# A change to a kernel

A Trainium2 kernel in raw Bass. Each change is traced through the code before it is run; then its result is given, and at the end why.

## The inputs

From the reference program:

~~~python
kernel_name = 'mk_xattn_seq_d4_seqx_r8_c7be42'
~~~

The reference program's inputs, by name, type and shape:

~~~text
x: float32 [32, 128, 128]
ctx_1024: float32 [32, 128, 128]
itok_BxS2_4_31999: int32 [32, 128]
ctxb_2048x64: float32 [32, 128, 64]
mask_BxS2_bf1: bool [32, 128]
mask_BxS_ik0: int32 [32, 128]
L0_xattn_sa_wq: float32 [128, 1024]
L0_xattn_sa_bq: float32 [1024]
L0_xattn_sa_wk: float32 [128, 1024]
L0_xattn_sa_bk: float32 [1024]
L0_xattn_sa_wv: float32 [128, 1024]
L0_xattn_sa_bv: float32 [1024]
L0_xattn_sa_wo: float32 [1024, 128]
L0_xattn_sa_bo: float32 [128]
L0_xattn_ca_wq: float32 [128, 1024]
L0_xattn_ca_bq: float32 [1024]
L0_xattn_ca_wk: float32 [128, 1024]
L0_xattn_ca_bk: float32 [1024]
L0_xattn_ca_wv: float32 [128, 1024]
L0_xattn_ca_bv: float32 [1024]
L0_xattn_ca_wo: float32 [1024, 128]
L0_xattn_ca_bo: float32 [128]
L0_xattn_ffn_w1: float32 [128, 512]
L0_xattn_ffn_b1: float32 [512]
L0_xattn_ffn_w2: float32 [512, 128]
L0_xattn_ffn_b2: float32 [128]
L0_xattn_ln1_g: float32 [128]
L0_xattn_ln1_b: float32 [128]
L0_xattn_ln2_g: float32 [128]
L0_xattn_ln2_b: float32 [128]
L0_xattn_ln3_g: float32 [128]
L0_xattn_ln3_b: float32 [128]
L1_xattn_Wq: float32 [128, 128]
L1_xattn_bq: float32 [128]
L1_xattn_Wk: float32 [128, 128]
L1_xattn_bk: float32 [128]
L1_xattn_Wv: float32 [128, 128]
L1_xattn_bv: float32 [128]
L2_xattn_e_wq: float32 [128, 128]
L2_xattn_e_wk: float32 [128, 128]
L2_xattn_e_wv: float32 [128, 128]
L2_xattn_e_wm: float32 [128, 128]
L2_xattn_e_w1: float32 [128, 256]
L2_xattn_e_w2: float32 [256, 128]
L2_xattn_e_g1: float32 [128]
L2_xattn_e_b1: float32 [128]
L2_xattn_e_g2: float32 [128]
L2_xattn_e_b2: float32 [128]
L2_xattn_d_wq0: float32 [128, 128]
L2_xattn_d_wk0: float32 [128, 128]
L2_xattn_d_wv0: float32 [128, 128]
L2_xattn_d_wm0: float32 [128, 128]
L2_xattn_d_wq1: float32 [128, 128]
L2_xattn_d_wk1: float32 [128, 128]
L2_xattn_d_wv1: float32 [128, 128]
L2_xattn_d_wm1: float32 [128, 128]
L2_xattn_d_w1: float32 [128, 256]
L2_xattn_d_w2: float32 [256, 128]
L2_xattn_d_g0: float32 [128]
L2_xattn_d_b0: float32 [128]
L2_xattn_d_g1: float32 [128]
L2_xattn_d_b1: float32 [128]
L2_xattn_d_g2: float32 [128]
L2_xattn_d_b2: float32 [128]
L3_xattn_A: float32 [64, 64]
L3_xattn_Bmat: float32 [128, 64]
L3_xattn_Cmat: float32 [64, 128]
L3_xattn_W_in: float32 [128, 128]
L3_xattn_b_in: float32 [128]
L3_xattn_W_qkv: float32 [384, 128]
L3_xattn_b_qkv: float32 [384]
L3_xattn_W_o: float32 [128, 128]
L3_xattn_b_o: float32 [128]
L3_xattn_W_prog: float32 [128, 64]
L3_xattn_b_prog: float32 [128]
L3_xattn_g1: float32 [128]
L3_xattn_beta1: float32 [128]
L3_xattn_g2: float32 [128]
L3_xattn_beta2: float32 [128]
~~~

## The kernel

This version passes the check below. Parts that the changes do not touch are left out, as marked.

~~~python
from contextlib import ExitStack
import numpy as np
import concourse.bass as bass
from concourse import mybir
F32 = mybir.dt.float32
BF16 = mybir.dt.bfloat16
I32 = mybir.dt.int32
U8 = mybir.dt.uint8
ALU = mybir.AluOpType
ACT = mybir.ActivationFunctionType
AX = mybir.AxisListType
B, T, E = 32, 128, 128
G = 4
GROUPS = B // G
GT = G * T
# ... lines 16 to 18 left out
H2, D2 = 8, 16
H3, D3 = 8, 16
FC0 = 4
FC2 = 2
NS = 64
# ... lines 24 to 62 left out
class Stream:
    def __init__(self, fills):
        self.order = [name for name, _, _ in fills]
        self.fill = {name: n + 1 for n, name in enumerate(self.order)}
        self.bank = {name: bank for name, bank, _ in fills}
        self.by = {name: by for name, _, by in fills}
        self.total = {"A": 0, "D": 0}
        self.rank = {}
        for name, _, by in fills:
            self.total[by] += 1
            self.rank[name] = self.total[by]
        self.fills = len(fills)
        self.before, last = {}, {}
        for name, bank, _ in fills:
            self.before[name] = last.get(bank)
            last[bank] = name
def main_fills():
    order, n = [], 0
    for item in (x for step in MAIN_STEPS for x in step if x[1] not in NO_FILL):
        tag, kind = item[:2]
# ... lines 83 to 92 left out
        if kind in ("v", "y", "n"):
            by = "D"
        elif kind in ("k", "o") or tag in ("ffn", "in"):
            by = "AD"[item[-1] % 2]
        else:
# ... lines 98 to 114 stand in the diff
        order += [((blk, "q"), 5, "D"), ((blk, "k"), 6, "D"), ((blk, "v"), 7, "A"),
                  ((blk, "kv", 0), 5, "D"), ((blk, "kv", 1), 6, "D"),
                  ((blk, "o", 0), 7, "D"), ((blk, "o", 1), 5, "D"), ((blk, "ot"), 6, "A"),
                  ((blk, "y"), 7, "D"), ((blk, "n"), 5, "D")]
# ... lines 119 to 121 left out
    order += [(("b3", "y"), 5, "D"), (("x3", "y"), 7, "D"), (("b3", "n"), 6, "D"), (("x3", "n"), 5, "D"),
              (("l3", "q"), 6, "D"), (("l3", "k"), 7, "A"), (("l3", "v"), 5, "A")]
    attention("l3")
    order += [(("l3", "ot"), 5, "A"), (("l3", "x"), 6, "D"), (("z3", "y"), 7, "D"), (("z3", "n"), 5, "D"),
# ... lines 126 to 131 stand in the diff
COLUMNS = ("L0_xattn_sa_bo", "L0_xattn_ca_bo", "L0_xattn_ffn_b2", "L0_xattn_sa_bq", "L0_xattn_sa_bk",
           "L0_xattn_ca_bq", "L0_xattn_ca_bk", "L0_xattn_ffn_b1")
VECTORS = ("L0_xattn_ln1_g", "L0_xattn_ln1_b", "L0_xattn_ln2_g", "L0_xattn_ln2_b", "L0_xattn_ln3_g",
           "L0_xattn_ln3_b", "L1_xattn_bq", "L1_xattn_bk", "L2_xattn_e_g1", "L2_xattn_e_b1",
# ... lines 136 to 166 left out
FINAL_GROUPS = [(n, 4) for n in range(0, FINAL_BLOCKS - 4, 4)] + [(FINAL_BLOCKS - 4, 3), (FINAL_BLOCKS - 1, 1)]
# ... lines 168 to 182 left out
def build_program(nc, I, out):
    with ExitStack() as ctx:
# ... lines 185 to 192 left out
        head16 = sb("head16", [128, 8])
# ... lines 194 to 206 left out
        w_l2f1 = {b: sb(f"w_l2f1_{b}", [128, FC2 * 128]) for b in ("en", "d1")}
        w_l2f2 = {b: sb(f"w_l2f2_{b}", [128, FC2, E]) for b in ("en", "d1")}
        turned = sb("turned", [128, len(TURNED), 128])
        w_b = sb("w_b", [128, 2 * NS])
# ... lines 211 to 213 left out
        qkvb = cols["L3_xattn_b_qkv"]
# ... lines 215 to 246 left out
        x_side = sb("x_side", [128, GT])
        c_side = sb("c_side", [128, GT])
        qT = sb("qT", [128, GT])
        attend = qT
        kx = sb("kx", [128, 4, GT])
        l1v = sb("l1v", [128, G, H1, D1 + 1])
        l2v = sb("l2v", [128, G, 129])
        l3v = sb("l3v", [128, G, H3, D3 + 1])
        x1T = sb("x1T", [128, GT])
        x_bias = sb("x_bias", [128, GT])
        encT = sb("encT", [128, GT])
        c2T = encT
        s_max = sb("s_max", [128, 2, 4])
        s_probs = sb("s_probs", [128, 2, 512])
        s_probsT = sb("s_probsT", [128, 2, 512])
        s_inv = sb("s_inv", [128, 2, 16])
        l2z = sb("l2z", [128, 2, 2 * H2])
        tok = sb("tok", [128, GT])
        tokT = kx[:, 3, :]
        k0, neg_q = s_probsT[:, 0, :], s_probsT[:, 1, :]
# ... lines 267 to 270 left out
        neg = [kx[:, 0, :], kx[:, 1, :]]
        expn = [kx[:, 2, :], kx[:, 3, :]]
        fin_rows = headsT
        l2h = kx[:, 0:2, :]
        l3b, l3x = encT[:, :], s_probsT[:, 1, :]
        zT = kx[:, 0, :]
# ... lines 277 to 290 left out
        consts_ready = sem("consts_ready")
        setup_filled = sem("setup_filled")
# ... lines 293 to 305 stand in the diff
        exp_ready = sem("exp_ready")
        residual_ready = sem("residual_ready")
# ... lines 308 to 314 left out
        def v1(name):
# ... lines 316 to 321 stand in the diff
            by = st.by[name]
            eng.wait_ge(emptied[st, by], i.at(st.total[by], st.rank[name]))
        def head_of(item, h):
            c, b0 = item[2] // 2, 2 * (item[2] % 2)
            part = slice(64 * h, 64 * h + 64)
            return (headsT[part, c, b0 * T:(b0 + 2) * T].rearrange("p (b q) -> p b q", b=2),
                    bank(MAIN, item)[part, :].rearrange("p (b h q) -> p b h q", b=2, h=2)[:, :, h, :])
        def wait_all_emptied(eng, i, st, names):
            last = {}
            for name in names:
                by = st.by[name]
                last[by] = max(last.get(by, 0), st.rank[name])
            for by, rank in last.items():
                eng.wait_ge(emptied[st, by], i.at(st.total[by], rank))
# ... lines 336 to 342 left out
        def _(sp):
            def load(s, n, dst, src):
                sp.dma_start(dst, src).then_inc(s, 16)
                n[0] += 16
            def load_inputs(g):
                for dst, name in ((x_in, "x"), (c_in, "ctx_1024")):
                    sp.dma_start(dst[:, :, :], I[name][g * G:g * G + G, :, :].rearrange("g t e -> t g e")).then_inc(group_in, 16)
# ... lines 350 to 399 left out
        def _(pool):
# ... lines 401 to 431 left out
            def root(i, st, tag, slot):
                tags = MAIN_LN if st is MAIN else SIDE_LN
                pool.wait_ge(stats_ready[st], i.at(len(tags), tags.index(tag) + 1))
                P.tensor_tensor(rstd[:, slot, :], var_eps[:, slot, :], minus_half[:, :], ALU.pow).then_inc(rstd_ready[st], 1)
            def main(i):
                kept = {("in", 0): ("a", "sa_bo"), ("ln1", "n"): ("b", "ca_bo"), ("ln2", "n"): ("a", "ffn_b2")}
                for step in MAIN_STEPS:
                    for item in step:
                        if item[1] == "y":
                            root(i, MAIN, item[0], 0)
                        if item in kept:
                            x, bias = kept[item]
                            wait_emptied(pool, i, MAIN, item)
                            carry_wait(5 + [*kept].index(item))
                            P.tensor_scalar(main_residual[:, :], xT[x][:, :], v1("L0_xattn_" + bias), None,
# ... lines 447 to 452 stand in the diff
                pool.wait_ge(handed, i.at(1, 1))
# ... lines 454 to 460 stand in the diff
                P.tensor_tensor(qT[:, :], neg_q, attend[:, :], ALU.mult).then_inc(queries_ready, 1)
# ... lines 462 to 464 left out
                for _ in range(SMALL["l1"][0] * G + 2):
                    yield
# ... lines 467 to 496 stand in the diff
                yield
                yield
                for _ in range(SMALL["l3"][0] * G + 2):
# ... lines 500 to 506 stand in the diff
                yield
# ... lines 508 to 510 left out
        def _(pe):
            mm = nc.tensor.matmul
# ... lines 513 to 515 left out
            def turn4(st, name, src):
                for b in range(G):
                    last = nc.tensor.transpose(bank(st, name)[:, b * 128:b * 128 + 128], src(b), ident[:, :])
                last.then_inc(filled[st], 1)
            def one(st, name, lhs, rhs):
                mm(bank(st, name)[0:lhs.shape[-1], :], lhs, rhs, start=True, stop=True).then_inc(filled[st], 1)
            def sums(st, tag, terms):
                for b in range(G):
                    dst = bank(st, (tag, "y"))[:, b * 128:b * 128 + 128]
                    todo = list(terms(b))
                    for n, (l, r) in enumerate(todo):
                        last = mm(dst, l, r, start=(n == 0), stop=(n == len(todo) - 1))
                last.then_inc(filled[st], 1)
            def norm_turn(i, st, tag, slot):
                wait_emptied(pe, i, st, (tag, "y"))
                turn4(st, (tag, "n"), lambda b: normed[slot][:, b, :])
            def token(x, b):
                return x[:, b * T:b * T + T]
# ... lines 534 to 566 left out
            def outputs(i, item):
# ... lines 568 to 575 left out
                last.then_inc(filled[MAIN], 1)
            def main(i):
                for step in MAIN_STEPS:
                    for item in step:
                        tag, kind = item[:2]
                        if tag == "in":
                            if kind == 0:
                                pe.wait_ge(group_in, i.at(48, 48))
# ... lines 584 to 587 left out
                        elif kind in ("q", "k", "v"):
                            if item == ("sa", "v", 0, 0):
                                pe.wait_ge(masks_taken, i.at(1, 1))
# ... lines 591 to 597 left out
                        elif kind == "y":
                            pe.wait_ge(main_residual_ready, i.at(3, MAIN_LN.index(tag) + 1))
# ... lines 600 to 608 left out
                        elif kind == "n":
                            before_filling(i, item, (tag, "y"))
                            turn4(MAIN, item, lambda b: main_normed[:, b, :])
                            if tag == "ln3":
# ... lines 613 to 756 stand in the diff
                pe.wait_ge(loaded_rest, n_rest[0])
                for k, (n, r, c, r0) in enumerate(TURNED):
                    last = nc.tensor.transpose(ps[0:c, 5 + k // 4, (k % 4) * 128:(k % 4) * 128 + r],
                                               kx[0:r, k // 4, (k % 4) * 128:(k % 4) * 128 + c], ident[0:r, 0:r])
# ... lines 761 to 769 left out
                mm(ps[:, 7, 0:1], wT("L3_xattn_W_o"), qkvb[:, 2:3], start=True, stop=True).then_inc(setup_filled, 1)
# ... lines 771 to 775 left out
            def scan_step(k):
                if k > 1:
                    pe.wait_ge(scan_silu, k - 1)
                mm(ps[:, k % 2, 0:B], aT, scan_in[:, k - 1, :], start=True, stop=True).then_inc(scan_mm, 1)
# ... lines 780 to 811 left out
        def _(act):
            A = nc.scalar.activation
            act.wait_ge(setup_step, SETUP_FIRST)
            def take(i, st, name, dst, fn, view=None, width=512, **kw):
                wait_filled(act, i, st, name)
                s = bank(st, name)[:, 0:width]
                A(dst, view(s) if view else s, fn, **kw).then_inc(emptied[st, "A"], 1)
            def exps(i, st, tag, before, u, src_max, dst, sums=None):
                act.wait_ge(max_ready[st], i.at(2 * UNITS if st is MAIN else SMALL_UNITS, before + u + 1))
                for h in range(4):
                    last = A(dst[:, u % dst.shape[1], h * 128:h * 128 + 128], bank(st, (tag, "s", u))[:, h * 128:h * 128 + 128],
                             ACT.Exp, bias=src_max[:, u % 2, h:h + 1], scale=1.0,
                             **({} if sums is None else {"accum_out": sums[:, u % 3, h:h + 1]}))
                last.then_inc(emptied[st, "A"], 1)
            def main(i):
                for step in MAIN_STEPS:
                    for item in step:
# ... lines 829 to 836 left out
                        elif kind == "q":
                            c = item[2]
                            take(i, MAIN, item, queries[:, c % 2, :], ACT.Identity,
                                 bias=scaled_bq[tag][:, c:c + 1], scale=D0 ** -0.5)
                        elif kind == "k":
                            c = item[2]
                            wait_filled(act, i, MAIN, item)
                            for h in range(2):
                                rows_of = slice(64 * h, 64 * h + 64)
                                last = A(keys[rows_of, c % 2, h, :], bank(MAIN, item)[rows_of, :], ACT.Identity,
                                         bias=cols[f"L0_xattn_{tag}_bk"][rows_of, c:c + 1], scale=1.0)
                            last.then_inc(emptied[MAIN, "A"], 1)
                        elif kind == "s":
                            exps(i, MAIN, tag, 0 if tag == "sa" else UNITS, item[2], neg_max, probs, prob_sums)
                        elif kind == "o":
                            wait_filled(act, i, MAIN, item)
                            for h in range(2):
                                dst, src = head_of(item, h)
                                last = A(dst, src, ACT.Copy)
                            last.then_inc(emptied[MAIN, "A"], 1)
                        elif kind == "t":
# ... lines 858 to 876 stand in the diff
                for _ in range(IDLE):
                    yield
                yield from attention_small(i, "l1", 0)
                for n, blk in enumerate(("en", "d0", "d1")):
# ... lines 881 to 898 stand in the diff
                        yield
                yield
# ... lines 901 to 918 stand in the diff
            for k in range(1, T):
                act.wait_ge(scan_mm, k)
                A(states[:, k, :], ps[0:NS, k % 2, 0:B], ACT.Silu).then_inc(scan_silu, 1)
        @block.vector
        def _(dve):
# ... lines 924 to 926 left out
            def link(i, s, ins):
                count[s] += 1
                ins.then_inc(s, 1)
                dve.wait_ge(s, i.at(each[s], count[s]))
# ... lines 931 to 961 left out
            def take(i, st, name, fn):
                wait_filled(dve, i, st, name)
                fn(bank(st, name)).then_inc(emptied[st, "D"], 1)
            def maxes(i, st, tag, u, dst):
                wait_filled(dve, i, st, (tag, "s", u))
                V.tensor_reduce(dst[:, u % 2, :], bank(st, (tag, "s", u)).rearrange(
                    "p (h k) -> p h k", h=4), AX.X, ALU.max, negate=True).then_inc(max_ready[st], 1)
            def moments(i, st, tag, slot, step):
                wait_filled(dve, i, st, (tag, "y"))
                for b in range(G):
                    last = V.bn_stats(stats[:, slot, b, :], bank(st, (tag, "y"))[:, b * 128:b * 128 + 128])
                link(i, step, last)
                V.memset(scratch[:, 0:1], 0.0)
                for b in range(G):
                    last = V.bn_aggr(meanvar[:, slot, b, :], stats[:, slot, b, :])
                link(i, step, last)
                V.tensor_scalar(var_eps[:, slot, :].unsqueeze(2), meanvar[:, slot, :, 1:2], 1e-12 if st is MAIN else 1e-5,
                                None, ALU.add).then_inc(stats_ready[st], 1)
            def normalise(i, st, tag, slot):
                tags = MAIN_LN if st is MAIN else SIDE_LN
                dve.wait_ge(rstd_ready[st], i.at(len(tags), tags.index(tag) + 1))
                for b in range(G):
                    last = V.tensor_scalar(normed[slot][:, b, :], bank(st, (tag, "y"))[:, b * 128:b * 128 + 128],
                                           meanvar[:, slot, b, 0:1], rstd[:, slot, b:b + 1], ALU.subtract, ALU.mult)
                last.then_inc(emptied[st, "D"], 1)
            def gain(i, st, tag, dst):
                g, b = (v1(n) for n in GB[tag])
                if tag in RESIDUALS:
                    dve.wait_ge(residual_ready, i.at(len(RESIDUALS), RESIDUALS.index(tag) + 1))
                    take(i, st, (tag, "n"), lambda s: V.scalar_tensor_tensor(
                        out=dst, in0=s, scalar=g, in1=residual[:, :], op0=ALU.mult, op1=ALU.add))
                else:
                    take(i, st, (tag, "n"), lambda s: V.tensor_scalar(dst, s, g, b, ALU.mult, ALU.add))
# ... lines 995 to 1018 left out
            def main(i):
                count[main_step] = 0
                make_masks(i)
                for step in MAIN_STEPS:
                    for item in step:
# ... lines 1024 to 1037 left out
                        elif kind == "k":
# ... lines 1039 to 1044 left out
                            last.then_inc(emptied[MAIN, "D"], 1)
# ... lines 1046 to 1053 left out
                        elif kind == "o":
                            wait_filled(dve, i, MAIN, item)
                            for h in range(2):
                                dst, src = head_of(item, h)
                                last = V.tensor_copy(dst, src)
                            last.then_inc(emptied[MAIN, "D"], 1)
# ... lines 1060 to 1067 left out
            def hand_over(i):
                wait_emptied(dve, i, MAIN, ("ln3", "n"))
                V.tensor_scalar(x_side[:, :], xT["b"][:, :], 1.0, None, ALU.mult)
                V.tensor_scalar(c_side[:, :], cT[:, :], 1.0, None, ALU.mult)
# ... lines 1072 to 1084 stand in the diff
                                               s_inv[:, b % 2, 0:n].unsqueeze(2).broadcast_to([128, n, d]), ALU.mult)
# ... lines 1086 to 1104 stand in the diff
                yield
                for _ in range(IDLE):
                    yield
                yield from attention_small(i, "l1")
# ... lines 1109 to 1181 stand in the diff
                    return slice(i.g * n, i.g * n + n)
# ... lines 1183 to 1189 stand in the diff
                yield
            interleave(main(once), setup_side(), [1] * SETUP_STEPS)
# ... lines 1192 to 1217 left out
~~~

## The check

Each version is built for the chip and then run in the instruction-level simulator with its race detector on. The run must end, and the outputs must be finite and agree with the reference within bounds. A version can fail by a data race, a semaphore race, a deadlock, NaN or inf, wrong values, a read of memory that it has not written, or a refusal by the build. The simulator fills memory that was never written with NaN and refuses most reads of bytes that still belong to an earlier tile.

## Change 1, to the kernel above

~~~diff
--- before.py
+++ after.py
@@ -98,17 +98,19 @@
             by = "A"
         order.append((item, bank, by))
     return order
-def side_fills():
+def side_fills(spare=()):
     order = []
+    def bank_of(kind, n):
+        return spare[kind] if spare and n % 2 else {"s": 5, "t": 6, "o": 7}[kind]
     def attention(tag):
         per = SMALL[tag][0]
         for u in range(per * G + 2):
             if u >= 2 and (u - 1) % per == 0:
-                order.append(((tag, "o", (u - 2) // per), 7, "D"))
+                order.append(((tag, "o", (u - 2) // per), bank_of("o", (u - 2) // per), "D"))
             if 1 <= u <= per * G:
-                order.append(((tag, "t", u - 1), 6, "AD"[u % 2]))
+                order.append(((tag, "t", u - 1), bank_of("t", u - 1), "AD"[u % 2]))
             if u < per * G:
-                order.append(((tag, "s", u), 5, "A"))
+                order.append(((tag, "s", u), bank_of("s", u), "A"))
     order += [(("l1", "q"), 5, "D"), (("l1", "k"), 6, "A"), (("l1", "v"), 7, "D")]
     attention("l1")
     for blk in ("en", "d0", "d1"):
@@ -126,6 +128,7 @@
               (("l3", "z"), 6, "A"), (("l3", "u"), 7, "D")]
     return order
 MAIN, SIDE = Stream(main_fills()), Stream(side_fills())
+LAST = Stream(side_fills({"s": 0, "t": 1, "o": 2}))
 MAIN_LN = ("ln1", "ln2", "ln3")
 SIDE_LN = ("en", "enf", "d0", "d1", "d1f", "b3", "x3", "z3")
 RESIDUALS = ("en", "enf", "d0", "d1", "d1f")
@@ -293,13 +296,17 @@
         setup_emptied = sem("setup_emptied")
         setup_step = sem("setup_step")
         filled = {MAIN: sem("filled_main"), SIDE: sem("filled_side")}
+        filled[LAST] = filled[SIDE]
         emptied = {(MAIN, "A"): sem("emptied_main_scalar"), (MAIN, "D"): sem("emptied_main_vector"),
                    (SIDE, "A"): sem("emptied_side_scalar"), (SIDE, "D"): sem("emptied_side_vector")}
+        emptied.update({(LAST, by): emptied[SIDE, by] for by in "AD"})
         main_step, side_step = sem("main_step"), sem("side_step")
         max_ready = {MAIN: sem("max_ready_main"), SIDE: sem("max_ready_side")}
+        max_ready[LAST] = max_ready[SIDE]
         scaled = sem("scaled")
         stats_ready = {MAIN: sem("stats_ready_main"), SIDE: sem("stats_ready_side")}
         rstd_ready = {MAIN: sem("rstd_ready_main"), SIDE: sem("rstd_ready_side")}
+        stats_ready[LAST], rstd_ready[LAST] = stats_ready[SIDE], rstd_ready[SIDE]
         queries_ready = sem("queries_ready")
         keys_ready = sem("keys_ready")
         neg_ready = sem("neg_ready")
@@ -316,6 +323,8 @@
             return cols[name]
         def bank(st, name):
             return ps[:, st.bank[name], :]
+        def side_stream(i):
+            return LAST if i.g == GROUPS - 1 else SIDE
         def wait_filled(eng, i, st, name):
             eng.wait_ge(filled[st], i.at(st.fills, st.fill[name]))
         def wait_emptied(eng, i, st, name):
@@ -447,6 +456,7 @@
                                             ALU.add).then_inc(main_residual_ready, 1)
                     yield
             def side(i):
+                S = side_stream(i)
                 def keep_residual(k, src, b):
                     carry_wait(3 + k)
                     P.tensor_scalar(residual[:, :], src, v1(b), None, ALU.add).then_inc(residual_ready, 1)
@@ -454,7 +464,7 @@
                 yield
                 carry_wait(2)
                 P.tensor_scalar(c2T[:, :], c_side[:, :], 2.0, None, ALU.mult).then_inc(keys_ready, 1)
-                wait_emptied(pool, i, SIDE, ("l1", "q"))
+                wait_emptied(pool, i, S, ("l1", "q"))
                 P.tensor_tensor(x_bias[:, :].rearrange("p (g r) -> p g r", g=G),
                                 x_side[:, :].rearrange("p (g r) -> p g r", g=G),
                                 l1_bv[:, :].unsqueeze(1).broadcast_to([128, G, 128]), ALU.add)
@@ -467,30 +477,30 @@
                 for blk in ("en", "d0", "d1"):
                     if blk == "en":
                         pool.wait_ge(keys_ready, i.at(1, 1))
-                        wait_emptied(pool, i, SIDE, ("l1", "o", G - 1))
+                        wait_emptied(pool, i, S, ("l1", "o", G - 1))
                         keep_residual(0, c2T[:, :], GB["en"][1])
                     elif blk == "d0":
-                        wait_emptied(pool, i, SIDE, ("enf", "n"))
+                        wait_emptied(pool, i, S, ("enf", "n"))
                         keep_residual(1, x1T[:, :], GB["d0"][1])
                     else:
-                        wait_emptied(pool, i, SIDE, ("d0", "n"))
+                        wait_emptied(pool, i, S, ("d0", "n"))
                         keep_residual(2, x_side[:, :], GB["d1"][1])
                     for _ in range(6):
                         yield
-                    root(i, SIDE, blk, 1)
+                    root(i, S, blk, 1)
                     yield
                     yield
                     if blk != "d0":
                         src = encT if blk == "en" else x1T
-                        wait_emptied(pool, i, SIDE, (blk, "n"))
+                        wait_emptied(pool, i, S, (blk, "n"))
                         keep_residual(3 + (blk == "d1"), src[:, :], GB[blk + "f"][1])
                         yield
-                        root(i, SIDE, blk + "f", 1)
-                        yield
-                        yield
-                        yield
-                root(i, SIDE, "b3", 1)
-                root(i, SIDE, "x3", 2)
+                        root(i, S, blk + "f", 1)
+                        yield
+                        yield
+                        yield
+                root(i, S, "b3", 1)
+                root(i, S, "x3", 2)
                 yield
                 yield
                 yield
@@ -500,7 +510,7 @@
                     yield
                 yield
                 yield
-                root(i, SIDE, "z3", 1)
+                root(i, S, "z3", 1)
                 yield
                 yield
                 yield
@@ -613,144 +623,151 @@
                                 wait_emptied(pe, i, MAIN, item)
                     yield
             def attention_small(i, tag, value):
+                S = side_stream(i)
                 per, d1 = SMALL[tag]
                 features = 128 // per
+                def scores_small(s):
+                    if s < per * G:
+                        b, q = s // per, s % per
+                        part = slice(features * q, features * q + features)
+                        mm(bank(S, (tag, "s", s)), qT[part, b * T:b * T + T],
+                           kx[part, :, b * T:b * T + T], start=True, stop=True).then_inc(filled[S], 1)
                 for s in range(per * G + 2):
+                    if S is LAST:
+                        scores_small(s)
                     if s >= 2:
                         u = s - 2
                         b, q = u // per, u % per
-                        wait_emptied(pe, i, SIDE, (tag, "t", u))
+                        wait_emptied(pe, i, S, (tag, "t", u))
                         if q == 0 and b:
-                            wait_emptied(pe, i, SIDE, (tag, "o", b - 1))
+                            wait_emptied(pe, i, S, (tag, "o", b - 1))
                         for h in range(4):
                             at = (q * 4 + h) * d1
-                            last = mm(bank(SIDE, (tag, "o", b))[:, at:at + d1], s_probsT[:, u % 2, h * 128:h * 128 + 128],
+                            last = mm(bank(S, (tag, "o", b))[:, at:at + d1], s_probsT[:, u % 2, h * 128:h * 128 + 128],
                                       value[:, b, q * 4 + h, :], start=True, stop=True)
                         if q == per - 1:
-                            last.then_inc(filled[SIDE], 1)
+                            last.then_inc(filled[S], 1)
                     if 1 <= s <= per * G:
                         u = s - 1
-                        wait_emptied(pe, i, SIDE, (tag, "s", u))
+                        wait_emptied(pe, i, S, (tag, "s", u))
                         if u:
-                            wait_emptied(pe, i, SIDE, (tag, "t", u - 1))
+                            wait_emptied(pe, i, S, (tag, "t", u - 1))
                         for h in range(4):
-                            last = nc.tensor.transpose(bank(SIDE, (tag, "t", u))[:, h * 128:h * 128 + 128],
+                            last = nc.tensor.transpose(bank(S, (tag, "t", u))[:, h * 128:h * 128 + 128],
                                                        s_probs[:, u % 2, h * 128:h * 128 + 128], ident[:, :])
-                        last.then_inc(filled[SIDE], 1)
-                    if s < per * G:
-                        b, q = s // per, s % per
-                        part = slice(features * q, features * q + features)
-                        mm(bank(SIDE, (tag, "s", s)), qT[part, b * T:b * T + T],
-                           kx[part, :, b * T:b * T + T], start=True, stop=True).then_inc(filled[SIDE], 1)
-                    yield
-                wait_emptied(pe, i, SIDE, (tag, "o", G - 1))
-            def token_values(name, src, w):
+                        last.then_inc(filled[S], 1)
+                    if S is SIDE:
+                        scores_small(s)
+                    yield
+                wait_emptied(pe, i, S, (tag, "o", G - 1))
+            def token_values(st, name, src, w):
                 for b in range(G):
-                    last = mm(bank(SIDE, name)[:, b * 128:b * 128 + 128], token(src, b), w, start=True, stop=True)
-                last.then_inc(filled[SIDE], 1)
+                    last = mm(bank(st, name)[:, b * 128:b * 128 + 128], token(src, b), w, start=True, stop=True)
+                last.then_inc(filled[st], 1)
             def wT(n, r0=0):
                 return turned[:, TURN[n, r0], :]
             def side(i):
+                S = side_stream(i)
                 pe.wait_ge(handed, i.at(1, 1))
-                one(SIDE, ("l1", "q"), wT("L1_xattn_Wq"), x_side[:, :])
-                one(SIDE, ("l1", "k"), wT("L1_xattn_Wk"), c_side[:, :])
-                token_values(("l1", "v"), c_side, wT("L1_xattn_Wv"))
+                one(S, ("l1", "q"), wT("L1_xattn_Wq"), x_side[:, :])
+                one(S, ("l1", "k"), wT("L1_xattn_Wk"), c_side[:, :])
+                token_values(S, ("l1", "v"), c_side, wT("L1_xattn_Wv"))
                 yield
                 yield
                 for _ in range(IDLE):
                     yield
                 pe.wait_ge(queries_ready, i.at(1, 1))
-                wait_emptied(pe, i, SIDE, ("l1", "k"))
-                wait_emptied(pe, i, SIDE, ("l1", "v"))
+                wait_emptied(pe, i, S, ("l1", "k"))
+                wait_emptied(pe, i, S, ("l1", "v"))
                 yield from attention_small(i, "l1", l1v)
                 for blk, q_src, kv_src in (("en", c2T, c2T), ("d0", x1T, x1T), ("d1", x_side, encT)):
                     def w(k):
                         return w_sq[:, SQUARES.index(L2W[blk].format(k)), :]
                     if blk == "d1":
-                        wait_emptied(pe, i, SIDE, ("d0", "n"))
-                    one(SIDE, (blk, "q"), w("q"), q_src[:, :])
+                        wait_emptied(pe, i, S, ("d0", "n"))
+                    one(S, (blk, "q"), w("q"), q_src[:, :])
                     for k in "kv":
                         for b in range(G):
-                            last = mm(bank(SIDE, (blk, k))[:, b * 128:b * 128 + 128], token(kv_src, b), w(k),
+                            last = mm(bank(S, (blk, k))[:, b * 128:b * 128 + 128], token(kv_src, b), w(k),
                                       start=True, stop=True)
-                        last.then_inc(filled[SIDE], 1)
-                    yield
-                    yield
-                    wait_emptied(pe, i, SIDE, (blk, "k"))
-                    wait_emptied(pe, i, SIDE, (blk, "v"))
+                        last.then_inc(filled[S], 1)
+                    yield
+                    yield
+                    wait_emptied(pe, i, S, (blk, "k"))
+                    wait_emptied(pe, i, S, (blk, "v"))
                     for b in range(G):
-                        last = mm(bank(SIDE, (blk, "kv", b // 2))[:, (b % 2) * 129:(b % 2) * 129 + 129],
+                        last = mm(bank(S, (blk, "kv", b // 2))[:, (b % 2) * 129:(b % 2) * 129 + 129],
                                   l2k[:, b * 128:b * 128 + 128], l2v[:, b, :], start=True, stop=True)
                         if b % 2:
-                            last.then_inc(filled[SIDE], 1)
+                            last.then_inc(filled[S], 1)
                     yield
                     for n in range(2):
-                        wait_emptied(pe, i, SIDE, (blk, "kv", n))
+                        wait_emptied(pe, i, S, (blk, "kv", n))
                     for b in range(G):
-                        last = mm(bank(SIDE, (blk, "o", b // 2))[:, (b % 2) * 136:(b % 2) * 136 + 136],
+                        last = mm(bank(S, (blk, "o", b // 2))[:, (b % 2) * 136:(b % 2) * 136 + 136],
                                   token(qT, b), kvb[:, b, :], start=True, stop=True)
                         if b % 2:
-                            last.then_inc(filled[SIDE], 1)
+                            last.then_inc(filled[S], 1)
                     yield
                     for n in range(2):
-                        wait_emptied(pe, i, SIDE, (blk, "o", n))
-                    turn4(SIDE, (blk, "ot"), lambda b: token(tok, b))
-                    yield
-                    wait_emptied(pe, i, SIDE, (blk, "ot"))
-                    sums(SIDE, blk, lambda b: [(token(tokT, b), w("m"))])
-                    yield
-                    yield
-                    norm_turn(i, SIDE, blk, 1)
-                    yield
-                    wait_emptied(pe, i, SIDE, (blk, "n"))
+                        wait_emptied(pe, i, S, (blk, "o", n))
+                    turn4(S, (blk, "ot"), lambda b: token(tok, b))
+                    yield
+                    wait_emptied(pe, i, S, (blk, "ot"))
+                    sums(S, blk, lambda b: [(token(tokT, b), w("m"))])
+                    yield
+                    yield
+                    norm_turn(i, S, blk, 1)
+                    yield
+                    wait_emptied(pe, i, S, (blk, "n"))
                     if blk != "d0":
                         src = encT if blk == "en" else x1T
                         for c in range(FC2):
-                            one(SIDE, (blk, "f", c), w_l2f1[blk][:, c * 128:c * 128 + 128], src[:, :])
-                        yield
-                        wait_emptied(pe, i, SIDE, (blk, "f", FC2 - 1))
-                        sums(SIDE, blk + "f", lambda b: [(token(l2h[:, c, :], b), w_l2f2[blk][:, c, :])
+                            one(S, (blk, "f", c), w_l2f1[blk][:, c * 128:c * 128 + 128], src[:, :])
+                        yield
+                        wait_emptied(pe, i, S, (blk, "f", FC2 - 1))
+                        sums(S, blk + "f", lambda b: [(token(l2h[:, c, :], b), w_l2f2[blk][:, c, :])
                                                          for c in range(FC2)])
                         yield
                         yield
-                        norm_turn(i, SIDE, blk + "f", 1)
-                        yield
-                        wait_emptied(pe, i, SIDE, (blk + "f", "n"))
-                turn4(SIDE, ("b3", "y"), lambda b: token(c_side, b))
-                turn4(SIDE, ("x3", "y"), lambda b: token(x_side, b))
-                yield
-                yield
-                norm_turn(i, SIDE, "b3", 1)
-                norm_turn(i, SIDE, "x3", 2)
-                yield
-                wait_emptied(pe, i, SIDE, ("x3", "n"))
-                one(SIDE, ("l3", "q"), wT("L3_xattn_W_qkv"), l3x)
-                one(SIDE, ("l3", "k"), wT("L3_xattn_W_qkv", 128), l3b)
-                token_values(("l3", "v"), l3b, wT("L3_xattn_W_qkv", 256))
-                yield
-                yield
-                wait_emptied(pe, i, SIDE, ("l3", "k"))
-                wait_emptied(pe, i, SIDE, ("l3", "v"))
-                wait_emptied(pe, i, SIDE, ("l3", "q"))
+                        norm_turn(i, S, blk + "f", 1)
+                        yield
+                        wait_emptied(pe, i, S, (blk + "f", "n"))
+                turn4(S, ("b3", "y"), lambda b: token(c_side, b))
+                turn4(S, ("x3", "y"), lambda b: token(x_side, b))
+                yield
+                yield
+                norm_turn(i, S, "b3", 1)
+                norm_turn(i, S, "x3", 2)
+                yield
+                wait_emptied(pe, i, S, ("x3", "n"))
+                one(S, ("l3", "q"), wT("L3_xattn_W_qkv"), l3x)
+                one(S, ("l3", "k"), wT("L3_xattn_W_qkv", 128), l3b)
+                token_values(S, ("l3", "v"), l3b, wT("L3_xattn_W_qkv", 256))
+                yield
+                yield
+                wait_emptied(pe, i, S, ("l3", "k"))
+                wait_emptied(pe, i, S, ("l3", "v"))
+                wait_emptied(pe, i, S, ("l3", "q"))
                 yield from attention_small(i, "l3", l3v)
-                turn4(SIDE, ("l3", "ot"), lambda b: token(tok, b))
-                yield
-                wait_emptied(pe, i, SIDE, ("l3", "ot"))
-                one(SIDE, ("l3", "x"), wT("L3_xattn_W_o"), tokT[:, :])
-                yield
-                wait_emptied(pe, i, SIDE, ("l3", "x"))
-                turn4(SIDE, ("z3", "y"), lambda b: token(x1T, b))
-                yield
-                yield
-                norm_turn(i, SIDE, "z3", 1)
-                yield
-                wait_emptied(pe, i, SIDE, ("z3", "n"))
-                one(SIDE, ("l3", "z"), wT("L3_xattn_W_in"), l3x)
-                yield
-                wait_emptied(pe, i, SIDE, ("l3", "z"))
-                one(SIDE, ("l3", "u"), w_b[:, :], zT)
-                yield
-                wait_emptied(pe, i, SIDE, ("l3", "u"))
+                turn4(S, ("l3", "ot"), lambda b: token(tok, b))
+                yield
+                wait_emptied(pe, i, S, ("l3", "ot"))
+                one(S, ("l3", "x"), wT("L3_xattn_W_o"), tokT[:, :])
+                yield
+                wait_emptied(pe, i, S, ("l3", "x"))
+                turn4(S, ("z3", "y"), lambda b: token(x1T, b))
+                yield
+                yield
+                norm_turn(i, S, "z3", 1)
+                yield
+                wait_emptied(pe, i, S, ("z3", "n"))
+                one(S, ("l3", "z"), wT("L3_xattn_W_in"), l3x)
+                yield
+                wait_emptied(pe, i, S, ("l3", "z"))
+                one(S, ("l3", "u"), w_b[:, :], zT)
+                yield
+                wait_emptied(pe, i, S, ("l3", "u"))
             def setup_side():
                 for _ in range(SETUP_STEPS - 4):
                     yield
@@ -858,19 +875,24 @@
                             take(i, MAIN, item, probsT[:, item[2] % 2, :], ACT.Copy)
                     yield
             def attention_small(i, tag, before):
+                S = side_stream(i)
                 units = SMALL[tag][0] * G
                 for s in range(units + 2):
-                    if 1 <= s <= units and SIDE.by[tag, "t", s - 1] == "A":
-                        take(i, SIDE, (tag, "t", s - 1), s_probsT[:, (s - 1) % 2, :], ACT.Copy)
-                    if s < units:
-                        exps(i, SIDE, tag, before, s, s_max, s_probs)
+                    if S is LAST and s < units:
+                        exps(i, S, tag, before, s, s_max, s_probs)
+                    if 1 <= s <= units and S.by[tag, "t", s - 1] == "A":
+                        take(i, S, (tag, "t", s - 1), s_probsT[:, (s - 1) % 2, :], ACT.Copy)
+                    if S is SIDE and s < units:
+                        exps(i, S, tag, before, s, s_max, s_probs)
                     yield
             def spread(i, name, fn, quad, quad_b):
-                wait_filled(act, i, SIDE, name)
+                S = side_stream(i)
+                wait_filled(act, i, S, name)
                 for j in range(4):
-                    last = A(kx[:, j, :], bank(SIDE, name), fn, bias=quad_b[:, j:j + 1], scale=quad[:, j:j + 1])
-                last.then_inc(emptied[SIDE, "A"], 1)
+                    last = A(kx[:, j, :], bank(S, name), fn, bias=quad_b[:, j:j + 1], scale=quad[:, j:j + 1])
+                last.then_inc(emptied[S, "A"], 1)
             def side(i):
+                S = side_stream(i)
                 spread(i, ("l1", "k"), ACT.Relu, quad8, quad8_b)
                 yield
                 yield
@@ -881,18 +903,18 @@
                     for m in range(2):
                         act.wait_ge(neg_ready, i.at(6, 2 * n + m + 1))
                         A(expn[m], neg[m], ACT.Exp).then_inc(exp_ready, 1)
-                    take(i, SIDE, (blk, "v"), l2v[:, :, 0:128], ACT.Copy,
+                    take(i, S, (blk, "v"), l2v[:, :, 0:128], ACT.Copy,
                          view=lambda s: s.rearrange("p (g n) -> p g n", g=G))
                     for _ in range(4):
                         yield
-                    take(i, SIDE, (blk, "ot"), tokT[:, :], ACT.Copy)
+                    take(i, S, (blk, "ot"), tokT[:, :], ACT.Copy)
                     yield
                     yield
                     yield
                     yield
                     if blk != "d0":
                         for c in range(FC2):
-                            take(i, SIDE, (blk, "f", c), l2h[:, c, :], ACT.Relu)
+                            take(i, S, (blk, "f", c), l2h[:, c, :], ACT.Relu)
                         yield
                         yield
                         yield
@@ -901,18 +923,18 @@
                 yield
                 yield
                 spread(i, ("l3", "k"), ACT.Identity, quad16, quad16_b)
-                take(i, SIDE, ("l3", "v"), l3v[:, :, :, 0:D3], ACT.Copy,
+                take(i, S, ("l3", "v"), l3v[:, :, :, 0:D3], ACT.Copy,
                      view=lambda s: s.rearrange("p (g h d) -> p g h d", g=G, h=H3))
                 yield
                 yield
                 yield from attention_small(i, "l3", SMALL["l1"][0] * G)
-                take(i, SIDE, ("l3", "ot"), tokT[:, :], ACT.Copy)
-                yield
-                yield
-                yield
-                yield
-                yield
-                take(i, SIDE, ("l3", "z"), zT, ACT.Identity, bias=v1("L3_xattn_b_in"), scale=1.0)
+                take(i, S, ("l3", "ot"), tokT[:, :], ACT.Copy)
+                yield
+                yield
+                yield
+                yield
+                yield
+                take(i, S, ("l3", "z"), zT, ACT.Identity, bias=v1("L3_xattn_b_in"), scale=1.0)
                 yield
                 yield
             passes(act, main, side, None)
@@ -1072,13 +1094,16 @@
                 dve.wait_ge(skip_loaded, i.at(16, 16))
                 V.tensor_scalar(attend[:, :], skip_in[:, :], 0.0, D1 ** -0.5, ALU.not_equal, ALU.mult).then_inc(handed, 1)
             def attention_small(i, tag):
+                S = side_stream(i)
                 per, d1 = SMALL[tag]
                 n, d = 4 * per, d1 - 1
                 for s in range(per * G + 2):
+                    if S is LAST and s < per * G:
+                        maxes(i, S, tag, s, s_max)
                     if s >= 2 and (s - 1) % per == 0:
                         b = (s - 2) // per
-                        wait_filled(dve, i, SIDE, (tag, "o", b))
-                        o = bank(SIDE, (tag, "o", b))[:, 0:n * d1].rearrange("p (h d) -> p h d", d=d1)
+                        wait_filled(dve, i, S, (tag, "o", b))
+                        o = bank(S, (tag, "o", b))[:, 0:n * d1].rearrange("p (h d) -> p h d", d=d1)
                         link(i, side_step, V.reciprocal(s_inv[:, b % 2, 0:n].unsqueeze(2), o[:, :, d:d1]))
                         at = slice(b * T, b * T + T)
                         last = V.tensor_tensor(tok[:, at].rearrange("p (h d) -> p h d", d=d), o[:, :, 0:d],
@@ -1086,19 +1111,20 @@
                         if tag == "l1":
                             link(i, side_step, last)
                             last = V.tensor_tensor(x1T[:, at], tok[:, at], x_bias[:, at], ALU.add)
-                        last.then_inc(emptied[SIDE, "D"], 1)
-                    if 1 <= s <= per * G and SIDE.by[tag, "t", s - 1] == "D":
-                        take(i, SIDE, (tag, "t", s - 1), lambda x: V.tensor_copy(
+                        last.then_inc(emptied[S, "D"], 1)
+                    if 1 <= s <= per * G and S.by[tag, "t", s - 1] == "D":
+                        take(i, S, (tag, "t", s - 1), lambda x: V.tensor_copy(
                             s_probsT[:, (s - 1) % 2, :], x))
-                    if s < per * G:
-                        maxes(i, SIDE, tag, s, s_max)
+                    if S is SIDE and s < per * G:
+                        maxes(i, S, tag, s, s_max)
                     yield
             def side(i):
+                S = side_stream(i)
                 count[side_step] = 0
-                wait_filled(dve, i, SIDE, ("l1", "q"))
+                wait_filled(dve, i, S, ("l1", "q"))
                 dve.wait_ge(handed, i.at(1, 1))
-                V.tensor_scalar(neg_q, bank(SIDE, ("l1", "q")), v1("L1_xattn_bq"), 0.0, ALU.add, ALU.max).then_inc(emptied[SIDE, "D"], 1)
-                take(i, SIDE, ("l1", "v"), lambda s: V.tensor_tensor(
+                V.tensor_scalar(neg_q, bank(S, ("l1", "q")), v1("L1_xattn_bq"), 0.0, ALU.add, ALU.max).then_inc(emptied[S, "D"], 1)
+                take(i, S, ("l1", "v"), lambda s: V.tensor_tensor(
                     l1v[:, :, :, 0:D1], s.rearrange("p (g h d) -> p g h d", g=G, h=H1),
                     l1_neg_bv[:, :].rearrange("p (h d) -> p h d", d=D1).unsqueeze(1).broadcast_to([128, G, H1, D1]), ALU.max))
                 yield
@@ -1109,73 +1135,73 @@
                 for n, blk in enumerate(("en", "d0", "d1")):
                     both = (((blk, "q"), qT[:, :]), ((blk, "k"), l2k[:, :]))
                     for m, (name, _) in enumerate(both):
-                        wait_filled(dve, i, SIDE, name)
-                        V.tensor_scalar(neg[m], bank(SIDE, name), 0.0, None, ALU.min).then_inc(neg_ready, 1)
+                        wait_filled(dve, i, S, name)
+                        V.tensor_scalar(neg[m], bank(S, name), 0.0, None, ALU.min).then_inc(neg_ready, 1)
                     yield
                     for m, (name, dst) in enumerate(both):
                         dve.wait_ge(exp_ready, i.at(6, 2 * n + m + 1))
-                        V.scalar_tensor_tensor(out=dst, in0=bank(SIDE, name), scalar=0.0, in1=expn[m],
-                                               op0=ALU.max, op1=ALU.add).then_inc(emptied[SIDE, "D"], 1)
+                        V.scalar_tensor_tensor(out=dst, in0=bank(S, name), scalar=0.0, in1=expn[m],
+                                               op0=ALU.max, op1=ALU.add).then_inc(emptied[S, "D"], 1)
                     yield
                     for m in range(2):
                         name = (blk, "kv", m)
-                        wait_filled(dve, i, SIDE, name)
-                        s = bank(SIDE, name)[:, 0:258].rearrange("p (g n) -> p g n", g=2)
+                        wait_filled(dve, i, S, name)
+                        s = bank(S, name)[:, 0:258].rearrange("p (g n) -> p g n", g=2)
                         for g in range(2):
                             V.tensor_tensor(kvb[:, 2 * m + g, 0:128].rearrange("p (h d) -> p h d", d=D2),
                                             s[:, g, 0:128].rearrange("p (h d) -> p h d", d=D2),
                                             head16[:, :].unsqueeze(2).broadcast_to([128, H2, D2]), ALU.mult)
                         V.tensor_tensor(kvb[:, 2 * m:2 * m + 2, 128:136], s[:, :, 128:129].broadcast_to([128, 2, 8]),
-                                        head16[:, :].unsqueeze(1).broadcast_to([128, 2, 8]), ALU.mult).then_inc(emptied[SIDE, "D"], 1)
+                                        head16[:, :].unsqueeze(1).broadcast_to([128, 2, 8]), ALU.mult).then_inc(emptied[S, "D"], 1)
                     yield
                     for m in range(2):
                         name = (blk, "o", m)
-                        wait_filled(dve, i, SIDE, name)
-                        s = bank(SIDE, name)[:, 0:272].rearrange("p (g n) -> p g n", g=2)
+                        wait_filled(dve, i, S, name)
+                        s = bank(S, name)[:, 0:272].rearrange("p (g n) -> p g n", g=2)
                         z = l2z[:, m, :].rearrange("p (g h) -> p g h", g=2)
                         link(i, side_step, V.tensor_scalar(z, s[:, :, 128:136], 1e-6, None, ALU.add))
                         link(i, side_step, V.reciprocal(z, z))
                         V.tensor_tensor(tok[:, 2 * m * 128:2 * m * 128 + 256].rearrange("p (g h d) -> p g h d", g=2, d=D2),
                                         s[:, :, 0:128].rearrange("p g (h d) -> p g h d", d=D2),
-                                        z.unsqueeze(3).broadcast_to([128, 2, H2, D2]), ALU.mult).then_inc(emptied[SIDE, "D"], 1)
-                    yield
-                    yield
-                    moments(i, SIDE, blk, 1, side_step)
-                    yield
-                    normalise(i, SIDE, blk, 1)
-                    yield
-                    gain(i, SIDE, blk, {"en": encT, "d0": x_side, "d1": x1T}[blk][:, :])
+                                        z.unsqueeze(3).broadcast_to([128, 2, H2, D2]), ALU.mult).then_inc(emptied[S, "D"], 1)
+                    yield
+                    yield
+                    moments(i, S, blk, 1, side_step)
+                    yield
+                    normalise(i, S, blk, 1)
+                    yield
+                    gain(i, S, blk, {"en": encT, "d0": x_side, "d1": x1T}[blk][:, :])
                     yield
                     if blk != "d0":
                         yield
-                        moments(i, SIDE, blk + "f", 1, side_step)
-                        yield
-                        normalise(i, SIDE, blk + "f", 1)
-                        yield
-                        gain(i, SIDE, blk + "f", {"en": encT, "d1": x_side}[blk][:, :])
-                        yield
-                moments(i, SIDE, "b3", 1, side_step)
-                moments(i, SIDE, "x3", 2, side_step)
-                yield
-                normalise(i, SIDE, "b3", 1)
-                normalise(i, SIDE, "x3", 2)
-                yield
-                gain(i, SIDE, "b3", l3b)
-                gain(i, SIDE, "x3", l3x)
-                yield
-                take(i, SIDE, ("l3", "q"), lambda s: V.tensor_scalar(qT[:, :], s, qkvb[:, 0:1], D3 ** -0.5, ALU.add, ALU.mult))
+                        moments(i, S, blk + "f", 1, side_step)
+                        yield
+                        normalise(i, S, blk + "f", 1)
+                        yield
+                        gain(i, S, blk + "f", {"en": encT, "d1": x_side}[blk][:, :])
+                        yield
+                moments(i, S, "b3", 1, side_step)
+                moments(i, S, "x3", 2, side_step)
+                yield
+                normalise(i, S, "b3", 1)
+                normalise(i, S, "x3", 2)
+                yield
+                gain(i, S, "b3", l3b)
+                gain(i, S, "x3", l3x)
+                yield
+                take(i, S, ("l3", "q"), lambda s: V.tensor_scalar(qT[:, :], s, qkvb[:, 0:1], D3 ** -0.5, ALU.add, ALU.mult))
                 yield
                 yield
                 yield from attention_small(i, "l3")
                 yield
-                take(i, SIDE, ("l3", "x"), lambda s: V.scalar_tensor_tensor(
+                take(i, S, ("l3", "x"), lambda s: V.scalar_tensor_tensor(
                     out=x1T[:, :], in0=s, scalar=l3_bo[:, :], in1=x_side[:, :], op0=ALU.add, op1=ALU.add))
                 yield
-                moments(i, SIDE, "z3", 1, side_step)
-                yield
-                normalise(i, SIDE, "z3", 1)
-                yield
-                gain(i, SIDE, "z3", l3x)
+                moments(i, S, "z3", 1, side_step)
+                yield
+                normalise(i, S, "z3", 1)
+                yield
+                gain(i, S, "z3", l3x)
                 yield
                 yield
                 def group(n):
@@ -1183,7 +1209,7 @@
                 link(i, side_step, V.tensor_tensor(x2_all[:, :, group(G)].rearrange("p t g -> p g t"),
                                                    x1T[:, :].rearrange("p (g t) -> p g t", g=G),
                                                    mod[:, group(G)].unsqueeze(2).broadcast_to([128, G, T]), ALU.add))
-                take(i, SIDE, ("l3", "u"), lambda s: V.tensor_scalar(
+                take(i, S, ("l3", "u"), lambda s: V.tensor_scalar(
                     u_all[:, :, group(G)].rearrange("p t g -> p g t"), s[NS:2 * NS, :].rearrange("p (g t) -> p g t", g=G),
                     0.0, None, ALU.add))
                 assert count[side_step] == SIDE_VSTEPS, count
~~~

### Trace

1. Hunks in order.
- `side_fills(spare)`: odd units of "s", "t", "o" may go to spare banks. The order of the appends is unchanged: o, then t, then s.
- `LAST = Stream(side_fills({"s": 0, "t": 1, "o": 2}))`: odd s in bank 0, odd t in bank 1, odd o in bank 2.
- The semaphores of LAST (`filled`, `emptied`, `max_ready`, `stats_ready`, `rstd_ready`) alias those of SIDE.
- `side_stream(i)`: LAST when `i.g == GROUPS - 1`, with GROUPS = 8.
- pool `side`: SIDE becomes S.
- pe `attention_small`: under LAST, `scores_small(s)` runs at the head of a step, and under SIDE at its end. `token_values` takes a stream.
- act `attention_small`: under LAST, `exps` of unit s runs before the copy of t(s-1).
- dve `attention_small`: under LAST, `maxes` runs before the o and t work.
- The remaining lines rename SIDE to S.

2. Is the number of fills the same? The appends are the same, with only the bank differing. `fills`, `total`, `rank`, `fill` and `by` of LAST therefore equal those of SIDE, and the `i.at` bases stay valid. The `S is LAST` and `S is SIDE` tests see the two objects that `side_stream` returns. The names are settled.

3. Are banks 0, 1 and 2 free in group 7? The main work of later groups would use them, and none follows group 7. The side waits on `handed`, and the vector engine gets there only after `wait_emptied(dve, i, MAIN, ("ln3", "n"))`, the end of the main chain. The bodies of `passes` and `main_fills` are partly left out, so the exact last fill of each bank cannot be listed. The scan later writes `ps[:, k % 2, 0:B]`; its start lines are left out too. On the printed lines nothing shows a clash.

4. Fill numbers against the order PE issues. For l1 the numbers (relative) are q 1, k 2, v 3. Step 0 gives s0 = 4, step 1 gives t0 = 5 and s1 = 6, step 2 gives t1 = 7 and s2 = 8. PE under LAST increments for s0 (4), then s1 (5), t0 (6), then s2 (7), t1 (8). The wait for t0 is `>= 5`, which s1 meets. Can a reader take t0 too early?

5. On DVE, step 1 runs `maxes` for s1 first, whose wait is `>= 6`, and 6 is reached only with t0 filled. The copy of t0 follows in the same queue, so it is covered. On ACT, step 2 runs `exps` for s2, which waits on `max_ready`. That increment follows DVE's wait for 8, so t1 is filled before ACT copies it. At a step with o the three increments again end on the same count. The step s = units has no score, and PE's order equals the list. The filled side holds through these indirect orders.

6. Overwrites by the early score. s2 goes to bank 5 over s0: PE waited for s0 emptied before t0 in step 1. s1 goes to bank 0. s3 goes over s1 in bank 0, after the wait on s1 emptied before t1 in step 2. `s_probs` slot 0 is rewritten by exps(s2) after max_ready for s2, which implies t1 and so t0 were transposed. `s_max` slot 0 is rewritten by max(s2) after fill 8, which implies s1's exps, and so s0's, are done. These close.

7. Now the emptied count for "A". Which fills does ACT empty? l1 k has rank 1 and s0 rank 2. In step 1, `"AD"[u % 2]` with u = 1 gives D for t0, and s1 has rank 3. In step 2, t1 goes to A with rank 4, and s2 has rank 5. In step 3, t2 goes to D and s3 has rank 6. In step 4, t3 has rank 7 and s4 rank 8.

8. ACT under LAST increments in this order: s0 → 2, s1 → 3; step 2 runs `exps` for s2 → 4 and then `take` of t1 → 5; s3 → 6; step 4 runs s4 → 7 and then t3 → 8. So the count 4 that stands for "t1 emptied" is reached by the exps of s2, before the copy of t1.

9. Who waits on t1? PE at step 3: `scores_small(3)` waits on nothing. Then u = 1 gives `wait_emptied(pe, i, S, (tag, "t", u))`, that is A >= 4. Next come four matmuls with `s_probsT[:, 1, ...]` as stationary operand. ACT writes exactly those bytes with `take(..., s_probsT[:, (s - 1) % 2, :], ACT.Copy)` at s = 2. The wait is satisfied once exps(s2) completes, while the copy is the next instruction on ACT.

10. Does another PE wait order the copy first? Before those matmuls, in step 2, PE waits t0 emptied (D), s1 emptied (A >= 3), and t0 again. With q = 1 no o wait is made. The wait for s2 emptied, A >= 5, stands after the o matmuls, in front of t2. DVE's progress is no help either, since none of its printed side waits up to there depends on the t1 copy. Nothing orders ACT's write of `s_probsT` slot 1 before PE's read. The same recurs at u = 3, 5 and so on, and in l3. PE can thus consume stale `s_probsT` contents (slot 1 last held `neg_q`), giving wrong numbers besides the race.

11. Under SIDE, ACT copies t1 first (4) and then runs exps(s2) (5), so the rank matches. Groups 0 to 6 are unaffected.

12. Vector ranks: DVE under LAST empties o before t, as listed, and `maxes` adds only to `max_ready`. No mismatch there.

13. Deadlock? Step 3 on PE for t2 needs A >= 5, which ACT supplies after t1's copy. That copy needs fill 7 and max_ready for s2, both from PE's step 2. DVE's max(s3) needs PE's step 3, whose waits rest on step 2's consumers. At an o step, o(b) needs o(b-1), which an earlier step empties. No cycle appears. Semaphore order: each count has one engine incrementing, so increments stay ordered and no semaphore race arises.

14. Weighing: the emptied rank of each A-side t in group 7 is off by one against ACT's new order, and the PE read of `s_probsT` is left unordered against ACT's write on every schedule. The detector should report that data race at the first odd unit of l1 in the last group, ahead of any wrong-value comparison. The bank reuse is the lesser risk. The forecast is a failure by data race.

Verdict before the run: it fails with a data race (chance of passing: 4 in 100).

### Result

The version failed with a data race.

~~~text
RaceCondition: Single-core race (core 0)
READ(s_probsT) without proper synchronization with prior op WRITE(s_probsT) which is Activation instruction #2778, but this READ is only synchronized with Activation instructions through #2777.
Prior Instruction I-14731 : ACT Activation wait:S[filled_side]>=777 out=[dt.float32@s_probsT_set+512:[[1024, 128], [1, 512]]] in=[dt.float32@ps_set+512:[[4096, 128], [1, 512]], 0, 1, 0] func=ActivationFunctionType.Copy  update:S[emptied_side_scalar]++1
Current Instruction I-9799 :  PE Matmult wait:S[emptied_side_scalar]>=361 out=[dt.float32@ps_set+3620:[[4096, 128], [1, 9]]] in=[dt.float32@l1v_set+36:[[576, 128], [1, 9]], dt.float32@s_probsT_set+512:[[1024, 128], [1, 128]]] start_tensor_calc=True stop_tensor_calc=True tile_size=(128, 128) tile_position=(0, 0) 
~~~

## Trying a fix

Steps 8 to 10 found this: PE's 361 is 7 × 51 + 4, the count `exps` of s2 reaches, while the `s_probsT` copy (fill 777 = 7 × 110 + 7) increments next. `side_fills` must number LAST in the issued order, scores first, which keeps the early score.

~~~diff
--- before.py
+++ after.py
@@ -106,9 +106,11 @@
         per = SMALL[tag][0]
         for u in range(per * G + 2):
+            if spare and u < per * G:
+                order.append(((tag, "s", u), bank_of("s", u), "A"))
             if u >= 2 and (u - 1) % per == 0:
                 order.append(((tag, "o", (u - 2) // per), bank_of("o", (u - 2) // per), "D"))
             if 1 <= u <= per * G:
                 order.append(((tag, "t", u - 1), bank_of("t", u - 1), "AD"[u % 2]))
-            if u < per * G:
+            if not spare and u < per * G:
                 order.append(((tag, "s", u), bank_of("s", u), "A"))
     order += [(("l1", "q"), 5, "D"), (("l1", "k"), 6, "A"), (("l1", "v"), 7, "D")]
~~~

LAST now lists score, output, transpose, as PE fills them, and ACT empties the score before the transpose. The wait for t1 becomes 362, which its copy reaches, and its fill becomes 778. Totals stay 51 and 110, vector ranks do not move, and l3 is mended too. No wait cycle appears. The remaining risk is banks 0 to 2 against the end of the main work or the scan, whose lines are partly left out. A pass is likely. Chance of passing: 90 in 100.

The patched version passed the check.

With LAST's scores listed first, the counted waits of the attention loop name the increments they are meant for, in l1 and l3 alike; the count shows this, and the pass bears out the cause. It is a cure: the early score, the engine loops and the spare banks all stay, and no wait is added. The doubt about banks 0 to 2 that rested on left-out lines did not come true in the simulator; the patched version was not run on a chip.

## Why change 1 failed

The rule comes from the code: a counted wait covers the compute event it is meant for only if the increments up to that count include the event's own or that of a later compute instruction of its engine; otherwise another wait or an explicit drain has to order the event. Before the change ACT copied each A-side t first and ran the next `exps` after, as the list said. A chip would be harmed, since its engines synchronise only through semaphores (Trainium skill, architecture page) and PE could read stale bytes of `s_probsT`; not run.

The trace in hindsight. Steps 7 to 10 decided it, by counting ACT's increments against the list and finding no other wait that orders the copy.

Step 14 is false in "the emptied rank of each A-side t in group 7 is off by one": t15 of l1 (step 16) and t7 of l3 (step 8) have no score in their step, so their ranks are right.

Step 3 rested on left-out lines about banks 0 to 2. The patched version keeps those banks and passes, which settles that doubt for the simulator. Its pass does not test step 5, and tests steps 6 and 13 only in part: the loops are unchanged, but with "s" listed first the filled waits differ (`maxes` of s2 waits for 7, not 8, relative to the group).

To carry over. When a change reorders one engine's work within a loop step and waits are derived from a list of ranks, recount that engine's increments against the list for an odd and an even middle step and for the last, and find which instruction really brings the count each wait names. Where it is not the intended one, look for another wait that orders the event: step 5 found one for the filled counts, and step 10 found none for the copy.
